# A change to a kernel

A Trainium2 kernel in raw Bass. Each change is traced through the code before it is run; then its result is given, and at the end why.

## The inputs

The reference program's inputs, by name, type and shape:

~~~text
x: float32 [8, 512, 256]
ctx_1024: float32 [8, 1024, 256]
L0_xattn_cos: float32 [1024, 32]
L0_xattn_sin: float32 [1024, 32]
L0_xattn_ln_lat_g: float32 [256]
L0_xattn_ln_lat_b: float32 [256]
L0_xattn_ln_ctx_g: float32 [256]
L0_xattn_ln_ctx_b: float32 [256]
L0_xattn_Wq: float32 [256, 1024]
L0_xattn_Wkv: float32 [256, 2048]
L0_xattn_Wo: float32 [1024, 256]
L0_xattn_bo: float32 [256]
L0_ffn_shared_up: float32 [1, 256, 1024]
L0_ffn_shared_down: float32 [1, 1024, 256]
L0_ffn_routed_up: float32 [8, 256, 1024]
L0_ffn_routed_down: float32 [8, 1024, 256]
L0_ffn_router_w: float32 [256, 8]
~~~

## The kernel

This version passes the check below. Parts that the changes do not touch are left out, as marked.

~~~python
from contextlib import ExitStack
from dataclasses import dataclass
import math
import concourse.bass as bass
from concourse import mybir
F32 = mybir.dt.float32
F32R = mybir.dt.float32r
I32 = mybir.dt.int32
ALU = mybir.AluOpType
ACT = mybir.ActivationFunctionType
AX = mybir.AxisListType
P = 128
# ... lines 13 to 17 left out
class Shapes:
    def __init__(self, x, ctx, cos, Wq, routed_up):
# ... lines 20 to 24 left out
        self.KD = self.D // P
        self.QT = self.N // P
        self.KT = self.S // P
# ... lines 28 to 34 left out
        assert 2 * self.HD == P and self.KD == 2 and self.N == 512 and self.KT == 8 and self.PAIRS == 8
def prepare(nc, sh, es, mem, x, ctx_in, cos, sin, lat_g, lat_b, ctx_g, ctx_b, Wq, Wkv, Wo, wpack, keep):
    KD, KT, QT, PAIRS, D, N = sh.KD, sh.KT, sh.QT, sh.PAIRS, sh.D, sh.N
    HS = sh.S // 2
    HD2 = sh.HD // 2
    free = [0]
    def sb(name, shape, at=None, dt=F32):
# ... lines 42 to 47 left out
    def sem(name):
        return es.enter_context(nc.semaphore(name))
    ident, tabs, wo, ones, gb = (keep[n] for n in ("ident", "tabs", "wo", "ones", "gb"))
    w_all, wv, ctx_all, lats = (keep[n] for n in ("w_all", "wv", "ctx_all", "lats"))
    cosT, sinT = tabs[:, 0], tabs[:, 1]
    ctxs = [ctx_all[:, h] for h in range(2)]
    AT = dict(k_two=0, k_rope=2048, x_raw=4096, probs=7168, k_two_split=13312, o=15360, o6=18432, x_all=25088, v1=30208,
              whole=32256, xn_T=33280, den_sb=34304)
    trig4 = sb("trig4", [P, 2, KT, 4, HD2], AT["k_two"])
    trig = sb("trig", [P, 2, KT, HD2], AT["k_rope"])
    xfull = sb("xfull0", [P, KD, N], AT["x_raw"])
    w_raw = sb("w_raw", [P, KD, 2, sh.INNER], AT["probs"])
    ctx = sb("ctx0", [P, KT, D], AT["k_two_split"])
# ... lines 61 to 64 left out
    wv_raw = sb("wv_raw", [P, KD, sh.INNER], AT["v1"])
    w_two = sb("w_two", [P, 2, 2, KD, P], AT["whole"], F32R)
    xn = sb("xn0", [P, QT, D], AT["xn_T"])
    neg_half = sb("neg_half", [P, KT], AT["den_sb"])
    stats, mv, r, ve, shift = (sb("stats0", [P, KT, 6]), sb("mv0", [P, KT, 2]), sb("r0", [P, KT]), sb("ve0", [P, KT]),
                               sb("shift0", [P, KT]))
# ... lines 71 to 74 left out
    s_trig, s_gb, s_wo = sem("s_trig"), sem("s_gb"), sem("s_wo")
    s_win, s_wrest, s_wvin = sem("s_win"), sem("s_wrest"), sem("s_wvin")
    s_cc, s_const = sem("s_cc"), sem("s_const")
    s_trig4, s_tabT, s_tab = sem("s_trig4"), sem("s_tabT"), sem("s_tab")
    s_hi, s_lo = sem("s_hi"), sem("s_lo")
    s_hirest, s_lorest, s_wvhi, s_wvlo = sem("s_hirest"), sem("s_lorest"), sem("s_wvhi"), sem("s_wvlo")
    s_wout = sem("s_wout")
    s_cin, s_x0in = sem("s_cin"), sem("s_x0in")
    s_cstat, s_cvar, s_crstd, s_cshift = sem("s_cstat"), sem("s_cvar"), sem("s_crstd"), sem("s_cshift")
    s_cnorm, s_cnormv = sem("s_cnorm"), sem("s_cnormv")
    s_xstat, s_xvar, s_xrstd, s_xnorm = sem("s_xstat"), sem("s_xvar"), sem("s_xrstd"), sem("s_xnorm")
    s_ctr, s_xtr = sem("s_ctr"), sem("s_xtr")
    s_cwhole, s_cfull, s_clo = sem("s_cwhole"), sem("s_cfull"), sem("s_clo")
    s_xfull, s_lats = sem("s_xfull"), sem("s_lats")
    raw = w_raw[:].rearrange("p k t (c n) -> p c t k n", n=P)
    BY_ACT, BY_DVE = (0, 2, 4), (1, 3, 5, 6, 7)
    def wv_part(a, k):
        return wv[:, :, a, k].rearrange("p d (h n) -> p d h n", n=P)
    def wv_whole(k):
        return wv_raw[:, k].rearrange("p (d h n) -> p d h n", h=2, n=P)
# ... lines 95 to 102 stand in the diff
        W = [ap.rearrange("(k p) n -> p k n", p=P) for ap in (Wkv[:, 0:sh.INNER], Wq)]
        for t in range(2):
            sp.dma_start(w_raw[:, :, t, 0:2 * P], W[t][:, :, 0:2 * P]).then_inc(s_win, 16)
        sp.dma_start(xt[:], x[0].rearrange("(p t) d -> p t d", p=P)).then_inc(s_x0in, 16)
        with nc.allow_non_contiguous_dma(reason="four vectors of 256 values"):
            for n, ap in enumerate((ctx_g, ctx_b, lat_g, lat_b)):
                sp.dma_start(gb[:, n], ap.rearrange("(k p) -> p k", p=P)).then_inc(s_gb, 16)
        sp.dma_start(wv_raw[:], Wkv[:, sh.INNER:].rearrange("(k p) n -> p k n", p=P)).then_inc(s_wvin, 16)
        for t in range(2):
            sp.dma_start(w_raw[:, :, t, 2 * P:], W[t][:, :, 2 * P:]).then_inc(s_wrest, 16)
        sp.dma_start(wo[:], Wo.rearrange("(c p) n -> p c n", p=P)).then_inc(s_wo, 16)
        to = wpack.rearrange("c p n -> p c n")
        sp.wait_ge(s_lo, KD)
        sp.dma_start(to[:, 0:2], w_all[:].rearrange("p c t a k n -> p c (t a k n)").bitcast(F32)).then_inc(s_wout, 16)
    def copy_weights(sp, i, free, signal):
        sp.wait_ge(s_wout, 16)
        sp.wait_ge(*free)
        sp.wait_ge(s_lorest, (KD, 3 * KD)[i])
        sp.dma_start(w_all[:, i].bitcast(F32), (w_two[:], w_five[:, 0])[i].bitcast(F32)).then_inc(signal, 16)
    def store_weights(sp):
        to = wpack.rearrange("c p n -> p c n")
        sp.dma_start(to[:, 2], w_two[:].rearrange("p t a k n -> p (t a k n)").bitcast(F32)).then_inc(s_wout, 16)
        sp.dma_start(to[:, 3:], w_five[:].rearrange("p c t a k n -> p c (t a k n)").bitcast(F32)).then_inc(s_wout, 16)
    def gpsimd(pool):
        pool.memset(ident[:], 0.0).then_inc(s_cc, 1)
        pool.memset(neg_half[:], -0.5)
        pool.memset(ones[:], 1.0)
        pool.wait_ge(s_cc, 1)
        pool.affine_select(out=ident[:], in_=ident[:], compare_op=ALU.not_equal, fill=1.0, base=0,
                           pattern=[[-1, P]], channel_multiplier=1).then_inc(s_cc, 1)
        pool.wait_ge(s_cc, 2)
        pool.memset(keep["zero"][:], 0.0).then_inc(s_const, 1)
    def gpsimd_low(pool):
        pool.wait_ge(s_const, 1)
        pool.wait_ge(s_cvar, 1)
        pool.tensor_tensor(r[:], ve[:], neg_half[:], ALU.pow).then_inc(s_crstd, 1)
        pool.wait_ge(s_xvar, 1)
# ... lines 140 to 146 stand in the diff
            v.wait_ge(s_stat, 2 * at + 1)
            v.memset(var[:], EPS)
            for t in range(tiles):
                last = v.bn_aggr(m[:, t], st[:, t])
            last.then_inc(s_stat, 1)
            v.wait_ge(s_stat, 2 * at + 2)
            v.tensor_tensor(var[:], m[:, :, 1], var[:], ALU.add).then_inc(s_var, 1)
        def apply(dst, src):
            for t in range(QT):
                last = v.tensor_scalar(dst[:, t], src[:, t], xmv[:, t, 0:1], xr[:, t:t + 1], ALU.subtract, ALU.mult)
            last.then_inc(s_xnorm, 1)
        def moments_of(src):
# ... lines 159 to 170 stand in the diff
        last.then_inc(s_cstat, 1)
        aggregate(stats, mv, ve, KT, s_cstat, s_cvar, 0)
        v.wait_ge(s_x0in, 16)
        moments_of(xt)
        aggregate(xstats, xmv, xve, QT, s_xstat, s_xvar, 0)
        v.wait_ge(s_crstd, 1)
        v.scalar_tensor_tensor(shift[:], mv[:, :, 0], -1.0, r[:], ALU.mult, ALU.mult).then_inc(s_cshift, 1)
        for t in BY_DVE:
            v.tensor_scalar(ctx[:, t], ctx[:, t], mv[:, t, 0:1], r[:, t:t + 1], ALU.subtract, ALU.mult).then_inc(s_cnormv, 1)
        for k in range(KD):
            v.wait_ge(s_hi, k + 1)
            v.tensor_tensor(w_all[:, :, :, 1, k], raw[:, 0:2, :, k], w_all[:, :, :, 0, k].bitcast(F32), ALU.subtract).then_inc(s_lo, 1)
        v.wait_ge(s_gb, 64)
        for k in range(KD):
            v.wait_ge(s_cfull, k + 1)
            v.tensor_scalar(full[0][:, k], tp[k][:].rearrange("p a b -> p (a b)"), gb[:, 0, k:k + 1], gb[:, 1, k:k + 1],
                            ALU.mult, ALU.add).then_inc(s_cwhole, 1)
        for h in range(2):
            if h == 0:
# ... lines 190 to 203 left out
    def vector_rest(v, n, m):
        for i, (whole, high, low) in enumerate(rest_parts()):
            if n <= i < m:
                v.wait_ge(s_hirest, i + 1)
                v.tensor_tensor(low, whole, high.bitcast(F32), ALU.subtract).then_inc(s_lorest, 1)
    def vector_x(v):
        v.wait_ge(s_xrstd, 2)
        for t in range(QT):
            last = v.tensor_scalar(xt[:, t], xn[:, t], xmv[:, t, 0:1], xr[:, t:t + 1], ALU.subtract, ALU.mult)
# ... lines 213 to 216 left out
    def tensor(pe):
        pe.wait_ge(s_const, 1)
        for n in range(2):
            pe.wait_ge(s_trig4, n + 1)
            for k in range(KT):
                last = pe.transpose(tp[4 + 2 * n + k // 4][:, k % 4], trig4[:, n, k].rearrange("p r d -> p (r d)"), ident[:])
# ... lines 223 to 230 left out
        pe.wait_ge(s_lo, KD)
        pe.wait_ge(s_tab, 2)
    def tensor_x(pe):
        pe.wait_ge(s_xnorm, 2)
        for k in range(KD):
            for j in range(4):
                last = pe.transpose(tp[4 + k][:, j], xt[:, j, k * P:(k + 1) * P], ident[:])
            last.then_inc(s_xtr, 1)
    def scale_shift(act, out, src, n, k):
        return act.activation(out, src[:].rearrange("p a b -> p (a b)"), ACT.Identity, bias=gb[:, n + 1, k:k + 1],
                              scale=gb[:, n, k:k + 1])
    def scalar(act):
        for n, ap in enumerate((cos, sin)):
            act.dma_start(trig[:, n], ap.rearrange("(p t) d -> p t d", p=P)).then_inc(s_trig, 16)
        def table(n, dst):
            act.wait_ge(s_tabT, n + 1)
            for k in range(2):
                last = act.activation(dst[:, 512 * k:512 * k + 512], tp[4 + 2 * n + k][:].rearrange("p a b -> p (a b)"), ACT.Copy)
            last.then_inc(s_tab, 1)
# ... lines 250 to 263 stand in the diff
                act.wait_ge(s_ctr, 2 * half + k + 1)
                last = scale_shift(act, ctxs[half][:, 0, k], tp[2 * half + k], 0, k)
                if half == 1:
                    last = scale_shift(act, full[half][:, k], tp[2 * half + k], 0, k)
                last.then_inc(s_cfull, 1)
        for k in range(KD):
            wv_high(k)
    def scalar_rest(act, n, m):
        for i, (whole, high, low) in enumerate(rest_parts()):
            if n <= i < m:
                act.wait_ge(s_wrest, 32)
                act.activation(high, whole, ACT.Copy).then_inc(s_hirest, 1)
    def scalar_x(act, k):
        act.wait_ge(s_xtr, k + 1)
        scale_shift(act, xfull[:, k], tp[4 + k], 2, k)
        scale_shift(act, lats[:, 0, k], tp[4 + k], 2, k).then_inc(s_xfull, 1)
# ... lines 280 to 286 stand in the diff
        return mem.enter_context(nc.sbuf_tensor(name, shape, dt))
    def ps(name, shape, dt=F32):
        return es.enter_context(nc.psum_tensor(name, shape, dt))
    def sem(name):
        return es.enter_context(nc.semaphore(name))
    ident, tabs, wo, ones, logits, gb = (keep[n] for n in ("ident", "tabs", "wo", "ones", "logits", "gb"))
    w_all, wv, ctx_all, lats = (keep[n] for n in ("w_all", "wv", "ctx_all", "lats"))
    cosT, sinT = tabs[:, 0], tabs[:, 1]
    w, ctxs = [w_all[:, i] for i in range(2)], [ctx_all[:, h] for h in range(2)]
    LAST = B - 1
    STEPS = KT
    PROBS = 4
    DUOS = PAIRS // 2
    VBANKS = KT // 2
    HALF = PAIRS // 2
    FIRST_HALF, SECOND_HALF = [(0, "k", 0), (0, "k", 1), (0, "v", 0)], [(1, "v", 1), (1, "q", 0)]
    IN_FIRST = {1: [(0, "c", 0)], 2: [(0, "c", 1)], 3: [(0, "x", 0)], 4: [(0, "c", 2)], 6: [(0, "t", 0)], 7: [(0, "t", 1)]}
    IN_SECOND = {3: [(1, "x", 1)], 4: [(1, "c", 3)]}
    AT_END = {1: [(1, "y", 2)], 2: [(1, "y", 3)], 6: [(1, "y", 0)], 7: [(1, "y", 1)]}
    PLAN = [FIRST_HALF + IN_FIRST.get(p, []) + SECOND_HALF[:1] + IN_SECOND.get(p, []) + SECOND_HALF[1:] + AT_END.get(p, [])
# ... lines 307 to 353 left out
    v0 = sb("v_nat0", [P, KT, 2 * P])
    probs = sb("probs", [P, PROBS, 2, N])
# ... lines 356 to 366 left out
    v1 = sb("v_nat1", [P, KT, 2 * P])
    v_nat = [v0, v1]
# ... lines 369 to 371 left out
    sizes = dict(wv=math.prod(wv.shape[1:]), ctx_all=math.prod(ctx_all.shape[1:]), lats=math.prod(lats.shape[1:]),
                 w_all=math.prod(w_all.shape[1:]), tabs=2 * S, wo=PAIRS * D, k_two=2 * S, k_rope=S, ctx_raw=QT * D, x_raw=QT * D,
                 v0=KT * 2 * P, probs=PROBS * 2 * N, k_split=4 * S, o=PAIRS * N, q_all=5 * N, sums=6 * N, x_all=3 * QT * D,
                 stage=4 * N, v1=KT * 2 * P, whole=2 * N, xn_T=KD * N)
# ... lines 376 to 384 left out
    sum_ps = ps("sum_ps", [P, 2, N])
# ... lines 386 to 412 left out
    s_zeroed = sem("s_zeroed")
# ... lines 414 to 430 left out
    def sync(sp, shared_weights, first_rows):
# ... lines 432 to 442 left out
        prep["sync"](sp)
        with nc.allow_non_contiguous_dma(reason="one row to all partitions"):
            sp.dma_start(bo_bc[:], bo.rearrange("(a n) -> a n", a=1).broadcast_to((P, D))).then_inc(s_bo, 16)
# ... lines 446 to 457 left out
        def store_stage(b, kind, n, at):
# ... lines 459 to 461 left out
            elif kind == "x":
# ... lines 463 to 475 left out
        def spread_rden(n):
# ... lines 477 to 479 left out
            for head in range(2):
                row = rden_d[2 * head:2 * head + 2].rearrange("(a c) n -> a (c n)", a=1)
                sp.dma_start(rden[64 * head:64 * head + 64], row.broadcast_to((64, N))).then_inc(s_rden, 16)
# ... lines 483 to 485 left out
        for i in range(2):
            sp.wait_ge(s_projout, FIRST_USES.index(("k", i, 1)) + 1)
            exchange((k_two, prep["k1_two"])[i], (s_swap, s_swap1)[i])
        sp.wait_ge(prep["lats"], 1)
        load_x_raw(1)
        for i in range(2):
            prep["copy_weights"](sp, i, (s_proj, FIRST_USES.index(("q", i, 0)) + 1), s_w[i])
        prep["store_weights"](sp)
        def slot(b, p):
# ... lines 495 to 501 left out
            if p == 0:
                sp.wait_ge(*prep["wout"])
# ... lines 504 to 533 left out
                    sp.wait_ge(s_proj, uses_before(b, p) + nth(b, p, "q", 0) + 1)
                    shared_weights()
            if last(b) and p == PAIRS - 2:
                sp.wait_ge(s_rope, B * PAIRS)
                first_rows()
            stores(p, 0)
        batches(sp, slot)
        def finish():
            store_norm(LAST, B + 1, LAST * NORMS + 2)
            for k in range(KD):
                store_stage(B, "t", k, 2 + k)
        return finish
    def gpsimd(pool):
        flat = xs.rearrange("r d -> (r d)").rearrange("(c p z) -> c p z", p=P, z=ZERO)
        PARTS = flat.shape[0] // B
        assert PARTS * B == flat.shape[0] and PARTS <= PAIRS
        prep["gpsimd"](pool)
        pool.memset(neg_half[:], -0.5)
        pool.memset(p_sum[1], 1.0)
        pool.memset(u_sb[0], 0.0)
# ... lines 554 to 560 stand in the diff
            pool.wait_ge(s_w[i], 16)
        pool.memset(x_out, 0.0).then_inc(s_zeroed, 1)
        pool.wait_ge(s_zeroed, 2)
        def rstd(i, n):
            pool.wait_ge(s_nvar, n)
            pool.tensor_tensor(n_rstd[i][:], n_var[i][:], neg_half[:], ALU.pow).then_inc(s_nrstd, 1)
        def slot(b, p):
            if p < PARTS:
                pool.dma_start(flat[b * PARTS + p], keep["zero"][:]).then_inc(s_zero, 16)
            if last(b):
                if p == NORMS - 1:
                    rstd(NORMS - 1, result_norm(b))
            elif p < NORMS:
                rstd(p, b * NORMS + (p + 1))
        batches(pool, slot)
        def last_rstd():
            rstd(NORMS - 1, LAST * NORMS + 2)
        def zeroed():
            pool.wait_ge(s_zero, 16 * flat.shape[0])
        return dict(last_rstd=last_rstd, zeroed=zeroed)
    def tensor(pe):
        pe.sem_inc(s_pv, PROBS - 2)
        def products(out, stationary, moving):
            n = 0
            for k in range(KD):
# ... lines 586 to 605 left out
        def project_out(y, to):
            pairs, i = ((0, HALF) if y < 2 else (HALF, PAIRS)), y % 2
            for p in range(*pairs):
                for t in range(2):
                    last = pe.matmul(proj[to][:, 256 * t:256 * t + 256], o[:, p, (2 * i + t) * P:(2 * i + t + 1) * P],
                                     wo[:, p], start=p == pairs[0] and t == 0, stop=p == pairs[1] - 1, skip_group_check=True)
            last.then_inc(s_proj, 1)
        prep["tensor"](pe)
        for at, (kind, i, n) in enumerate(FIRST_USES):
            if at >= 2:
                pe.wait_ge(s_projout, at - 1)
            if kind == "k":
                pe.wait_ge(prep["clo"], n + 1)
                project(i, at % 2, 0, ctxs[n])
            elif kind == "q":
                pe.wait_ge(prep["lats"], 1)
                project(i, at % 2, 1, lats)
            else:
                pe.wait_ge(prep["wvlo"], KD)
                project_v(0, n, at % 2)
            if at == 3:
                prep["tensor_x"](pe)
        pe.wait_ge(s_rw, 16)
        pe.wait_ge(s_zeroed, 1)
        pe.wait_ge(prep["lats"], 1)
        pe.matmul(sum_ps[:, 1], v1[:, STEPS - 1, 0:P], probs[:, PROBS - 1, 0], start=True, stop=False, skip_group_check=True)
        def transpose_rows(src, k, to, normed):
            pe.wait_ge(s_normed, normed)
            for t in range(QT):
                last = pe.transpose(proj[to][:, t * P:(t + 1) * P], src[:, t, k * P:(k + 1) * P], ident[:])
            last.then_inc(s_proj, 1)
        def route(copied, to):
            pe.wait_ge(s_projout, copied)
            for t in range(QT):
                for k in range(KD):
                    last = pe.matmul(to[:, t * E:(t + 1) * E], xn_T[:, k, t * P:(t + 1) * P], rw[:, k],
                                     start=k == 0, stop=k == KD - 1)
            last.then_inc(s_lg, 1)
        def weigh_tile(p, j):
            for head in range(2):
                cols = P * (p % 2) + 64 * head
                last = pe.matmul(sum_ps[64 * head:64 * head + 64, p % 2], v_nat[p // 2 % 2][:, j, cols:cols + 64],
                                 probs[:, j % PROBS, head], start=j == 0, stop=j == STEPS - 1, skip_group_check=True)
            last.then_inc(s_pv, 1)
        def slot(b, p):
            G = p * STEPS
            before_p = (p - 1) % PAIRS
            def scores_of(j):
# ... lines 654 to 656 left out
                pe.wait_ge(s_exp, b * (PAIRS * STEPS) + (G + j + 1))
                score(p % 2, j)
            def projections(half):
                if p == PAIRS - 1 and half == 1:
                    pe.wait_ge(s_dencp, b * PAIRS + (p + 2))
                    route(act_before(b, p, nth(b, p, "t", 1) + 1), sum_ps[:, before_p % 2])
                for i, (at, kind, n) in enumerate(plan(b, p)):
# ... lines 664 to 671 left out
                        pe.wait_ge(s_lat, b * 16 + 16)
                    one_back = plan(b, p)[i - 1] if i >= 1 else plan_before(b, p)[-1]
                    pe.wait_ge(s_projout, act_before(b, p, i) - (one_back[1] != "y"))
                    if (plan(b, p)[i - 2] if i >= 2 else plan_before(b, p)[i - 2])[1] == "y":
                        pe.wait_ge(s_yev, y_before(b, p) + (2 if i >= 2 else 1))
                    if kind == "c":
                        transpose_rows(ctx_raw, n % 2, to, b * NORMS + (1 if n < 2 else 4))
                    elif kind == "x":
                        transpose_rows(x_raw, n, to, b * NORMS + 3)
                    elif kind == "t":
                        transpose_rows(xn, n, to, result_norm(b))
                    elif kind == "y":
                        if p == 1:
                            pe.wait_ge(*prep["wo"])
                        pe.wait_ge(s_o, b * PAIRS + (p + 2))
                        project_out(n, to)
                    elif kind == "v":
                        project_v((p // 2 + 1) % DUOS, 2 * (p % 2) + n, to)
                    else:
                        project(p % 2, to, 0 if kind == "k" else 1, ctxs[n] if kind == "k" else lats)
            def weigh_two_of_before():
                pe.wait_ge(s_clip, b * (PAIRS * STEPS) + (G + 2))
                for j in (STEPS - 2, STEPS - 1):
                    weigh_tile(before_p, j)
            def weigh_two(j):
                pe.wait_ge(s_clip, b * (PAIRS * STEPS) + (G + j + 4))
                if j == 0:
                    pe.wait_ge(s_projout, act_before(b, p))
                    pe.wait_ge(s_dencp, b * PAIRS + (p + 1))
                    if p == 0:
                        pe.wait_ge(s_lgout, b + 1)
                for t in (j, j + 1):
                    weigh_tile(p, t)
            def sums_of_before():
                pe.wait_ge(s_add, b * (PAIRS * STEPS) + (G + PROBS))
                pe.wait_ge(s_u, b * PAIRS + (p + 2))
                for c in range(4):
                    last = pe.matmul(sum_ps[32 * c:32 * c + 32, before_p % 2, 0:N // 2], ones[:, 0:32],
                                     p_sum[before_p % 2][:, c // 2, (N // 2) * (c % 2):(N // 2) * (c % 2) + N // 2],
                                     start=True, stop=True)
                last.then_inc(s_den, 1)
            for half in range(2):
                j = 4 * half
                scores_of(j)
# ... lines 716 to 727 left out
        def last_sums():
            pe.wait_ge(s_clip, B * (PAIRS * STEPS) + 2)
            for j in (STEPS - 2, STEPS - 1):
                weigh_tile(PAIRS - 1, j)
            pe.wait_ge(s_add, B * (PAIRS * STEPS) + PROBS)
            pe.wait_ge(s_dencp, B * PAIRS + 1)
            pe.wait_ge(s_lgout, B + 1)
            for head in range(2):
                last = pe.matmul(sum_ps[64 * head:64 * head + 64, 0], ones[:], p_sum[(PAIRS - 1) % 2][:, head], start=True, stop=True)
# ... lines 737 to 750 left out
    def scalar(act, split_weights):
# ... lines 752 to 755 left out
        def exponentiate(j):
            act.activation(probs[:, j % PROBS], scores[j % 2][:], ACT.Exp, scale=float(HD) ** -0.5).then_inc(s_exp, 1)
        def copy_k(half, src, to=kT):
            act.activation(to[:, 512 * half:512 * half + 512], proj[src][:], ACT.Copy).then_inc(s_projout, 1)
        def copy_q(i, src):
            act.activation(q_split[i][:, 0], proj[src][:], ACT.Copy).then_inc(s_qhi, 1)
            act.activation(qT[:], proj[src][:], ACT.Copy).then_inc(s_projout, 1)
        def copy_v(i, vbank, src):
            act.activation(v_nat[i][:, 2 * vbank:2 * vbank + 2].rearrange("p t n -> p (t n)"),
                           proj[src][:], ACT.Copy).then_inc(s_projout, 1)
        def high_k(i):
            act.activation(k_split[i][:, 0], k_rope[:], ACT.Copy).then_inc(s_khi, 1)
        prep["scalar"](act)
        for at, (kind, i, n) in enumerate(FIRST_USES):
            if (kind, i) == ("q", 0):
                act.wait_ge(s_rope, 1)
                high_k(0)
            act.wait_ge(s_proj, at + 1)
            if kind == "k":
                copy_k(n, at % 2, (kT, prep["k1_two"][:, 0])[i])
            elif kind == "q":
                if i == 1:
                    act.wait_ge(s_qlo, 1)
# ... lines 779 to 789 stand in the diff
            if kind == "t":
                act.activation(xn_T[:, n], proj[src][:], ACT.Copy)
                act.activation(stage[i][:, 0], proj[src][:], ACT.Copy).then_inc(s_projout, 1)
            else:
                m, k = (0, n % 2) if kind == "c" else (2, n)
                how = dict(bias=gb[:, m + 1, k:k + 1], scale=gb[:, m, k:k + 1])
                act.activation(whole[i], proj[src][:], ACT.Identity, **how)
                act.activation(stage[i][:, 0], proj[src][:], ACT.Identity, **how).then_inc(s_projout, 1)
        def normalize(dst, src, i, n):
            act.wait_ge(s_nshift, n)
            for t in range(QT):
                last = act.activation(dst[:, t], src[:, t], ACT.Identity, bias=n_shift[i][:, t:t + 1], scale=n_rstd[i][:, t:t + 1])
            last.then_inc(s_normed, 1)
        def copy_logits(to, n, src):
            act.wait_ge(s_lg, n)
            act.activation(logits[:, bass.ds(to * QT, QT)], src[:, 0:QT * E].rearrange("p (t e) -> p t e", e=E),
                           ACT.Copy).then_inc(s_lgout, 1)
        def copy_values(p):
            act.activation(u_sb[p % 2], sum_ps[:, p % 2], ACT.Copy).then_inc(s_u, 1)
        def slot(b, p):
            first, G = uses_before(b, p), p * STEPS
            before_p = (p - 1) % PAIRS
            def exps(*tiles):
                for t in tiles:
# ... lines 814 to 819 stand in the diff
                    if at != half or kind not in kinds:
                        continue
                    act.wait_ge(s_proj, first + i + 1)
                    if kind == "k":
                        if n == 0:
                            act.wait_ge(s_rope, b * PAIRS + (p + 2))
                        copy_k(n, bank(b, p, i))
                        if n == 0:
                            high_of_next()
                    elif kind == "q":
                        act.wait_ge(s_qlo, b * PAIRS + (p + 2))
                        act.wait_ge(s_scores, b * (PAIRS * STEPS) + (G + STEPS))
                        copy_q(p % 2, bank(b, p, i))
                    elif kind in "cxt":
                        if p == 1:
                            act.wait_ge(*prep["wout"])
                        at = stage_no(b, kind, n)
                        to_stage(kind, n, bank(b, p, i), at, 4 * b + at // 2)
                    else:
                        if n == 0:
                            act.wait_ge(s_pv, b * (PAIRS * STEPS) + (G + PROBS - 2))
                        copy_v((p // 2 + 1) % 2, 2 * (p % 2) + n, bank(b, p, i))
            def high_of_next():
                act.wait_ge(s_rope, b * PAIRS + (p + 2))
                act.wait_ge(s_scores, b * (PAIRS * STEPS) + (G + 2))
# ... lines 845 to 852 left out
            act.wait_ge(s_pv, b * (PAIRS * STEPS) + (G + PROBS))
# ... lines 854 to 858 left out
            act.activation(den_sb[:], sum_ps[:, before_p % 2, 0:N // 2], ACT.Copy).then_inc(s_dencp, 1)
            exps(4, 5)
            evict(1, "vcxt")
            if p == PAIRS - 1:
                copy_logits((b + (B - 1)) % B, b + 1, sum_ps[:, before_p % 2])
# ... lines 864 to 877 left out
        def last_values():
            act.wait_ge(s_pv, B * (PAIRS * STEPS) + PROBS)
# ... lines 880 to 892 left out
    def vector(v, split_weights):
        v.sem_inc(s_add, PROBS)
        v.sem_inc(s_clip, 2)
        v.sem_inc(s_o, 1)
        def clip_two(j):
            pr = probs[:, j % PROBS:j % PROBS + 2]
            v.tensor_scalar(pr, pr, EXP_LO, EXP_HI, ALU.max, ALU.min).then_inc(s_clip, 2)
        def times_cos(two=k_two):
            v.tensor_tensor(k_rope[:], two[:, 0], cosT, ALU.mult).then_inc(s_cos, 1)
        def times_sin(two=k_two):
            v.tensor_tensor(two[:, 1], two[:, 1], sinT, ALU.mult).then_inc(s_sin, 1)
# ... lines 904 to 906 left out
            v.tensor_tensor(k_split[i][:, 1], k_rope[:], k_split[i][:, 0].bitcast(F32), ALU.subtract).then_inc(s_klo, 1)
        def low_q(i):
            v.tensor_tensor(q_split[i][:, 1], qT[:], q_split[i][:, 0].bitcast(F32), ALU.subtract).then_inc(s_qlo, 1)
        prep["vector"](v)
        for i, two in enumerate((k_two, prep["k1_two"])):
            v.wait_ge(s_projout, FIRST_USES.index(("k", i, 1)) + 1)
            if i == 1:
                v.wait_ge(s_klo, 1)
            times_cos(two)
            if i == 0:
                prep["vector_x"](v)
                prep["vector_wv"](v)
            v.wait_ge((s_swap, s_swap1)[i], 64)
            times_sin(two)
            v.wait_ge(s_sin, i + 1)
            v.wait_ge(s_cos, i + 1)
            add_rope(two)
            if i == 0:
                prep["vector_lats"](v)
                v.wait_ge(s_khi, 1)
# ... lines 927 to 934 stand in the diff
                last = v.bn_stats(n_stats[:, t], src[:, t])
            last.then_inc(s_nstat, 1)
            v.wait_ge(s_nstat, 2 * m - 1)
            v.memset(n_var[i][:], EPS)
            for t in range(QT):
                last = v.bn_aggr(n_mv[i][:, t], n_stats[:, t])
            last.then_inc(s_nstat, 1)
            v.wait_ge(s_nstat, 2 * m)
            v.tensor_tensor(n_var[i][:], n_mv[i][:, :, 1], n_var[i][:], ALU.add).then_inc(s_nvar, 1)
        def norm_shift(i, m):
            v.wait_ge(s_nrstd, m)
            v.scalar_tensor_tensor(n_shift[i][:], n_mv[i][:, :, 0], -1.0, n_rstd[i][:], ALU.mult, ALU.mult).then_inc(s_nshift, 1)
        def low_stage(kind, n, at, copied):
            v.wait_ge(s_projout, copied)
            src = xn_T[:, n] if kind == "t" else whole[at % 2]
            v.tensor_tensor(stage[at % 2][:, 1], src, stage[at % 2][:, 0].bitcast(F32), ALU.subtract).then_inc(s_lo, 1)
        def add_norm(m, normed):
            v.wait_ge(s_normed, normed)
            v.tensor_tensor(x_out, x_out, xn, ALU.add).then_inc(s_start, 1)
# ... lines 954 to 958 left out
        def slot(b, p):
            n, G = b * PAIRS, p * STEPS
            def clip(j):
                v.wait_ge(s_exp, b * (PAIRS * STEPS) + (G + j + 4))
# ... lines 963 to 967 left out
            def next_moments():
                if p in (0, 3):
                    v.wait_ge(s_craw, 32 * b + (16 if p == 0 else 32))
                elif p == 1:
                    v.wait_ge(s_xraw, 16 * b + 16)
                elif p == 2:
# ... lines 974 to 977 left out
            def add_up(j):
                g = b * (PAIRS * STEPS) + (G + j + 1)
                to = p_sum[p % 2]
                v.wait_ge(s_clip, g + 2)
                if j == 1:
                    v.wait_ge(s_dencp, n + (p + 1))
                    v.tensor_tensor(to, probs[:, 0], probs[:, 1], ALU.add).then_inc(s_add, 2)
                else:
                    v.wait_ge(s_add, g - 1 + PROBS)
                    v.tensor_tensor(to, to, probs[:, j % PROBS], ALU.add).then_inc(s_add, 1)
            def multiply_out():
# ... lines 989 to 995 left out
                v.tensor_tensor(o[:, q], u_sb[p % 2], rden[:], ALU.mult).then_inc(s_o, 1)
            clip(0)
            add_up(1)
            if not (last(b) and p == PAIRS - 1):
                v.wait_ge(s_projout, act_before(b, p))
                v.wait_ge(s_scores, b * (PAIRS * STEPS) + (G + 2))
# ... lines 1002 to 1017 left out
            if not last(b) or p < PAIRS - 2:
                v.wait_ge(s_projout, act_before(b, p, 2))
                v.wait_ge(s_klo, n + (p + 2))
                times_cos()
            clip(4)
            if p == NORMS - 1 or p < NORMS and not last(b):
                norm_shift(p, result_norm(b) if p == NORMS - 1 else b * NORMS + (p + 1))
            add_up(4)
            add_up(5)
            v.wait_ge(s_denb, 16 * PAIRS * b + 16 * (p + 1))
            v.wait_ge(s_denc, 16 * PAIRS * b + 16 * (p + 1))
            v.reciprocal(rden8[:], den8[:]).then_inc(s_recip, 1)
            if not last(b) or p < PAIRS - 2:
                v.wait_ge(s_swap, 64 * PAIRS * b + 64 * (p + 2))
                times_sin()
                v.wait_ge(s_sin, n + (p + 3))
                v.wait_ge(s_cos, n + (p + 3))
                add_rope()
            low_stages(p, 0)
            if p == NORMS:
                v.wait_ge(s_xin, b * 16 + 16)
                v.tensor_tensor(x_in, x_in, bo_bc[:].unsqueeze(1).broadcast_to((P, QT, D)), ALU.add).then_inc(s_bias, 1)
            if p == 1:
                v.wait_ge(s_zeroed, 2)
            if p in Y_SLOT:
                i = nth(b, p, "y", Y_SLOT[p])
                v.wait_ge(s_proj, uses_before(b, p) + i + 1)
                v.wait_ge(s_yev, y_before(b, p) + 1)
                if Y_SLOT[p] == 0:
                    v.wait_ge(s_bias, b + 1)
                    v.wait_ge(s_out, 16 * b + 16)
                out_part(Y_SLOT[p], bank(b, p, i))
            if last(b) and p == PAIRS - 2:
                split_weights(v, 1)
            if last(b) and p == PAIRS - 1:
                split_weights(v, 3)
                split_weights(v, 4)
            clip(6)
            add_up(6)
            add_up(7)
        batches(v, slot)
        def last_sums():
            v.wait_ge(s_rden, 32 * PAIRS * B + 32)
            v.wait_ge(s_u, B * PAIRS + 1)
            v.tensor_tensor(o[:, PAIRS - 2], u_sb[(PAIRS - 2) % 2], rden[:], ALU.mult).then_inc(s_o, 1)
            v.wait_ge(s_den, B * PAIRS + 1)
            v.wait_ge(s_o, B * PAIRS + 2)
            v.reciprocal(rden[:], sum_ps[:, 0]).then_inc(s_last, 1)
            v.wait_ge(s_last, 1)
            v.wait_ge(s_u, B * PAIRS + 2)
            v.tensor_tensor(o[:, PAIRS - 1], u_sb[(PAIRS - 1) % 2], rden[:], ALU.mult).then_inc(s_o, 1)
# ... lines 1069 to 1080 left out
    done = dict(
        proj=(s_proj, uses_before(B, 0) + 2 + KD), out=(s_out, 16 * (B + 1)), xn=(s_xnout, 16 * (B + 2)),
        stage=[(s, 16 * (4 * LAST + 3)) for s in s_stage], klo=(s_klo, B * PAIRS), craw=(s_craw, 16 * (2 * LAST + 1)),
        xraw=(s_xraw, 16 * B), pv=(s_pv, B * PAIRS * STEPS + PROBS), scores=(s_scores, B * PAIRS * STEPS), exp=(s_exp, B * PAIRS * STEPS + 2),
        add=(s_add, B * PAIRS * STEPS + PROBS), u=(s_u, B * PAIRS + 2), last=(s_last, 1), o=(s_o, B * PAIRS + 3),
        v0=(s_pv, (B * PAIRS - 2) * STEPS + PROBS), lo=(s_lo, LAST * len(STAGED) + 4),
# ... lines 1087 to 1089 left out
    return dict(sync=sync, gpsimd=gpsimd, tensor=tensor, scalar=scalar, vector=vector, sizes=sizes, psum=(scores, sum_ps, proj), done=done,
# ... lines 1091 to 1105 left out
def expert_tables(sh, sb):
    QT, NT, ROUTED = sh.QT, sh.B * sh.QT, sh.BIG + sh.SMALL
# ... lines 1108 to 1111 left out
def experts(nc, sh, es, mem, att, start, xn_d, xnT, xs, ys, shared_up, shared_down, routed_up, routed_down, out, ident, logits, tables):
    KD, QT, D, B, N, E, F = sh.KD, sh.QT, sh.D, sh.B, sh.N, sh.E, sh.F
    U, UNITS, BIG, SMALL, DW = sh.U, sh.UNITS, sh.BIG, sh.SMALL, sh.DW
    FT = F // P
    NT = B * QT
# ... lines 1117 to 1122 left out
    def sem(name):
        return es.enter_context(nc.semaphore(name))
# ... lines 1125 to 1133 left out
    AT = att["sizes"]
# ... lines 1135 to 1145 left out
    raw[1] = over(AT["probs"], ("raw10", [P, KD * F]), ("raw11", [P, KD * F]))
# ... lines 1147 to 1151 left out
    acc0, acc1 = over(AT["v1"], ("acc0", [P, QT, D]), ("acc1", [P, QT, D]))
# ... lines 1153 to 1156 left out
    scores, sum_ps, proj = att["psum"]
# ... lines 1158 to 1174 left out
    probs = routing([NT, E])
# ... lines 1176 to 1193 left out
    yp = sum_ps[:].rearrange("p h (t d) -> p (h t) d", d=D)
# ... lines 1195 to 1250 left out
        last = [small(SMALL // 2 - 1, 0), small(SMALL // 2 - 1, 1), small(SMALL // 2, 0), late(0), late(1), None, None]
# ... lines 1252 to 1274 left out
    def split_shared(which, eng, n):
# ... lines 1276 to 1279 left out
        whole, to = raw[0][m][:, 512 * q:512 * q + 1024], (up, down)[m][0]
        high, low = to[:, 0, 512 * q:512 * q + 1024], to[:, 1, 512 * q:512 * q + 1024]
        if which == "high":
            if c % 4 == 0:
                eng.wait_ge((s_rawup, s_rawdown)[m][0], 16)
            eng.activation(high, whole, ACT.Copy).then_inc(s_whi, 2)
# ... lines 1286 to 1436 left out
    def tensor(pe, tail):
# ... lines 1438 to 1459 left out
        def down_product(t, f):
            pe.wait_ge(s_hlo, t.c0 + (f + 1))
            if f == 0:
# ... lines 1463 to 1466 left out
                elif t.batch == 0:
# ... lines 1468 to 1471 left out
            for h in range(2 if t.half else 1):
                g = 2 * f + h if t.half else f
                for q in range(QT // 2 if t.half else QT):
                    at = U * h + q * P
                    for n, (hpart, wp) in enumerate(((0, 0), (1, 0), (0, 1))):
                        last = pe.matmul(yp[:, q], hs[:, hpart, at:at + P], down[t.wu][:, wp, g * D:(g + 1) * D],
                                         start=g == 0 and n == 0 and q % 2 == 0, stop=g == FT - 1 and n == 2, skip_group_check=True)
# ... lines 1479 to 1496 left out
        def body(t, n, m):
# ... lines 1498 to 1515 left out
            elif n is not None:
# ... lines 1517 to 1524 left out
    def scalar(act, tail):
        def high_weights(u, wu, c, wide):
            n, q = c // 4, c % 4
            act.activation((up, down)[n][wu][:, 0, 512 * q:512 * (q + wide)], raw[u][n][:, 512 * q:512 * (q + wide)],
                           ACT.Copy).then_inc(s_whi, wide)
# ... lines 1530 to 1538 left out
        def body(t, n, m):
            wide = 2 if t.half else 1
            for f in range(2, t.steps + (2 if n is not None else 0)):
# ... lines 1542 to 1552 left out
                if t.batch == 0 and f == 7:
                    act.wait_ge(s_maxed, 1)
                    act.activation(probs, probs, ACT.Exp).then_inc(s_re, 1)
# ... lines 1556 to 1568 left out
            if t.batch is None:
# ... lines 1570 to 1575 left out
                act.activation(y_sb[t.u][:, 0:q], yp[:, 0:q], ACT.Copy).then_inc(s_y, 1)
        tiles(act, body)
    def vector(v, tail):
# ... lines 1579 to 1593 left out
        def over_e(ap):
            return ap.unsqueeze(2).broadcast_to((P, NT, E))
# ... lines 1596 to 1605 left out
        v.tensor_tensor(probs, logits[:], over_e(mx), ALU.subtract).then_inc(s_maxed, 1)
        v.wait_ge(s_re, 1)
        then(v.tensor_reduce(tot, probs, AX.X, ALU.add))
        then(v.reciprocal(rtot, tot))
        then(v.tensor_tensor(probs, probs, over_e(rtot), ALU.mult))
        shared_sum(shared(0))
        v.wait_ge(s_const, 1)
        e_bc = e_less[:].unsqueeze(1).broadcast_to((P, NT, E))
        for n in range(2):
            src = probs if n == 0 else below
            then(v.tensor_reduce(gate[n][:], src, AX.X, ALU.max))
            then(v.tensor_tensor(tmp, src, over_e(gate[n][:]), ALU.is_equal))
            then(v.tensor_tensor(tmp, tmp, e_bc, ALU.mult))
            then(v.tensor_reduce(best[n], tmp, AX.X, ALU.min))
            then(v.tensor_tensor(sel[n], over_e(best[n]), e_bc, ALU.is_equal))
            if n == 0:
                then(v.scalar_tensor_tensor(below, sel[0], -2.0, probs, ALU.mult, ALU.add))
# ... lines 1623 to 1628 left out
        then(v.tensor_tensor_scan(run.rearrange(flat), ones_e, counts_et.rearrange(flat), 0.0, ALU.mult, ALU.add))
        v.tensor_copy(count[:, 0:1], run[:, 0, NT - 1:NT])
        then(v.tensor_tensor(count[:, 1:E], run[:, 1:E, NT - 1], run[:, 0:E - 1, NT - 1], ALU.subtract))
        def steps_below(dst, to, n):
            then(v.tensor_tensor(many[:, :, 0:n], count.unsqueeze(2).broadcast_to((P, E, n)), to, ALU.is_gt))
            then(v.tensor_reduce(dst, many[:, :, 0:n], AX.X, ALU.add))
        def scan(dst, src):
            then(v.tensor_tensor_scan(dst, ones_e[:, 0:E], src, 0.0, ALU.mult, ALU.add))
# ... lines 1637 to 1639 left out
        then(v.tensor_scalar(base, u_at, float(U), None, ALU.mult))
        then(v.tensor_tensor(base[:, 1:E], base[:, 1:E], run[:, 0:E - 1, NT - 1], ALU.subtract))
        then(v.tensor_tensor(run, run, counts_et, ALU.subtract))
        then(v.tensor_tensor(run, run, base.unsqueeze(2).broadcast_to((P, E, NT)), ALU.add))
        then(v.tensor_tensor(pos, rank_ps[0].rearrange("p (t e) -> p t e", e=E),
                             run.rearrange("p e t -> p t e"), ALU.add))
        for n in range(2):
            then(v.tensor_tensor(tmp, sel[n], pos, ALU.mult))
# ... lines 1648 to 1656 left out
        def tables(part):
            if part == 0:
# ... lines 1659 to 1661 left out
                then(v.tensor_scalar(taken, t_at, -1.0, float(BIG), ALU.mult, ALU.add))
                then(v.scalar_tensor_tensor(taken, taken, 0.0, twos, ALU.max, ALU.min))
                then(v.scalar_tensor_tensor(rest, taken, -2.0, units, ALU.mult, ALU.add))
            if part == 1:
                scan(s_end, rest)
                then(v.tensor_tensor(s_at, s_end, rest, ALU.subtract))
                then(v.scalar_tensor_tensor(big_a, t_at, -2.0, u_at, ALU.mult, ALU.add))
                then(v.scalar_tensor_tensor(small_a, taken, 2.0, u_at, ALU.mult, ALU.add))
                then(v.tensor_tensor(small_a, small_a, s_at, ALU.subtract))
                then(v.tensor_scalar(small_a, small_a, -float(LIFT), None, ALU.add))
            if part in (2, 3):
                lo, n, no, at, end, unit = ((0, BIG, big_no, t_at, t_end, big_a), (BIG, SMALL, small_no, s_at, s_end, small_a))[part - 2]
                own, own2 = hit[:, lo:lo + n], hit2[:, lo:lo + n]
                def each(ap):
                    return ap.unsqueeze(1).broadcast_to((P, n, E))
                then(v.tensor_tensor(own, each(at), no, ALU.is_le))
                then(v.tensor_tensor(own2, each(end), no, ALU.is_gt))
                then(v.tensor_tensor(own, own, own2, ALU.mult))
                then(v.tensor_tensor(own2, own, each(unit), ALU.mult))
                then(v.tensor_reduce(tile_u[:, lo:lo + n], own2, AX.X, ALU.add))
                then(v.tensor_tensor(own2, own, each(e_less[:]), ALU.mult))
                then(v.tensor_reduce(tile_e[:, lo:lo + n], own2, AX.X, ALU.min))
            if part == 4:
                then(v.scalar_tensor_tensor(tile_u[:, 0:BIG], big_no[:, :, 0], 2.0, tile_u[:, 0:BIG], ALU.mult, ALU.add))
                then(v.tensor_tensor(tile_u[:, BIG:], tile_u[:, BIG:], small_no[:, :, 0], ALU.add))
                then(v.tensor_scalar(tile_u[:, BIG:], tile_u[:, BIG:], float(LIFT), float(UNITS), ALU.add, ALU.min))
                then(v.tensor_scalar(tile_at[:], tile_u[:], float(U), None, ALU.mult))
# ... lines 1689 to 1712 left out
        def address(n):
# ... lines 1714 to 1716 left out
            v.scalar_tensor_tensor(aside[:, 0:q], mine, 0.0, spare[:, 0:q], ALU.is_equal, ALU.mult)
# ... lines 1718 to 1720 left out
        def combine(b, n):
# ... lines 1722 to 1727 left out
            for t in range(QT):
                q = b * QT + t
                last = v.scalar_tensor_tensor(acc[b][:, t], gat[b % GATS][:, t, n], gate[n][:, q:q + 1], acc[b][:, t], ALU.mult, ALU.add)
# ... lines 1731 to 1766 left out
def build(nc, x, ctx_1024, cos, sin, lat_g, lat_b, ctx_g, ctx_b, Wq, Wkv, Wo, bo,
          shared_up, shared_down, routed_up, routed_down, router_w, out):
    sh = Shapes(x, ctx_1024, cos, Wq, routed_up)
    KD, PAIRS, B, N, D = sh.KD, sh.PAIRS, sh.B, sh.N, sh.D
# ... lines 1771 to 1782 left out
    with ExitStack() as es:
        def sb(name, shape, dt=F32):
            return es.enter_context(nc.sbuf_tensor(name, shape, dt))
# ... lines 1786 to 1789 left out
        with ExitStack() as mem:
# ... lines 1791 to 1795 left out
            with ExitStack() as first:
                prep = prepare(nc, sh, es, first, x, ctx_1024, cos, sin, lat_g, lat_b, ctx_g, ctx_b, Wq, Wkv, Wo, wpack, keep)
            att = attention(nc, sh, es, mem, prep, x, ctx_1024, bo, router_w, wpack, ctxT, latT, start, xn_d, xnT, xs, den_d, rden_d, keep)
# ... lines 1799 to 1833 left out
~~~

## The check

Each version is built for the chip and then run in the instruction-level simulator with its race detector on. The run must end, and the outputs must be finite and agree with the reference within bounds. A version can fail by a data race, a semaphore race, a deadlock, NaN or inf, wrong values, a read of memory that it has not written, or a refusal by the build. The simulator fills memory that was never written with NaN and refuses most reads of bytes that still belong to an earlier tile.

## Change 1, to the kernel above

~~~diff
--- before.py
+++ after.py
@@ -95,8 +95,8 @@
     def rest_parts():
         for k in range(KD):
             yield raw[:, 2, :, k], w_two[:, :, 0, k], w_two[:, :, 1, k]
-        for t in range(2):
-            for k in range(KD):
+        for k in range(KD):
+            for t in range(2):
                 yield raw[:, 3:, t, k], w_five[:, :, t, 0, k], w_five[:, :, t, 1, k]
     def sync(sp):
         sp.dma_start(ctx[:], ctx_in[0].rearrange("(p t) d -> p t d", p=P)).then_inc(s_cin, 16)
@@ -140,7 +140,6 @@
         pool.tensor_tensor(xr[:], xve[:], neg_half[:, 0:QT], ALU.pow).then_inc(s_xrstd, 1)
         pool.wait_ge(s_xvar, 2)
         pool.tensor_tensor(xr[:], xve[:], neg_half[:, 0:QT], ALU.pow).then_inc(s_xrstd, 1)
-        pool.wait_ge(s_lorest, 3 * KD)
         pool.wait_ge(s_wvlo, KD)
     def vector(v):
         def aggregate(st, m, var, tiles, s_stat, s_var, at):
@@ -159,12 +158,6 @@
             for t in range(QT):
                 last = v.bn_stats(xstats[:, t], src[:, t])
             last.then_inc(s_xstat, 1)
-        v.wait_ge(s_trig, 32)
-        for n in range(2):
-            for q in range(4):
-                sign = -1.0 if n == 1 and q % 2 == 0 else 1.0
-                last = v.tensor_scalar(trig4[:, n, :, q], trig[:, n], sign, None, ALU.mult)
-            last.then_inc(s_trig4, 1)
         v.wait_ge(s_cin, 16)
         for t in range(KT):
             last = v.bn_stats(stats[:, t], ctx[:, t])
@@ -250,14 +243,19 @@
         def wv_high(k):
             act.wait_ge(s_wvin, 16)
             act.activation(wv_part(0, k), wv_whole(k), ACT.Copy).then_inc(s_wvhi, 1)
-        table(0, cosT)
+        act.wait_ge(s_trig, 32)
+        act.activation(trig4[:, 0], trig[:, 0].unsqueeze(2).broadcast_to((P, KT, 4, HD2)), ACT.Copy).then_inc(s_trig4, 1)
+        for q, sign in ((0, -1.0), (1, 1.0)):
+            last = act.activation(trig4[:, 1, :, q::2], trig[:, 1].unsqueeze(2).broadcast_to((P, KT, 2, HD2)), ACT.Copy, scale=sign)
+        last.then_inc(s_trig4, 1)
         act.wait_ge(s_win, 32)
         for k in range(KD):
             act.activation(w_all[:, :, :, 0, k], raw[:, 0:2, :, k], ACT.Copy).then_inc(s_hi, 1)
-        table(1, sinT)
         act.wait_ge(s_cshift, 1)
         for j in BY_ACT:
             act.activation(ctx[:, j], ctx[:, j], ACT.Identity, bias=shift[:, j:j + 1], scale=r[:, j:j + 1]).then_inc(s_cnorm, 1)
+        table(0, cosT)
+        table(1, sinT)
         act.wait_ge(s_gb, 64)
         for half in range(2):
             for k in range(KD):
@@ -280,7 +278,7 @@
     return dict(sync=sync, store_weights=store_weights, gpsimd=gpsimd, gpsimd_low=gpsimd_low, vector=vector, vector_x=vector_x,
                 vector_lats=vector_lats, vector_wv=vector_wv, vector_rest=vector_rest, copy_weights=copy_weights, tensor=tensor, tensor_x=tensor_x, scalar=scalar, scalar_rest=scalar_rest, scalar_x=scalar_x,
                 w_two=w_two, w_five=w_five, k1_two=k1_two, clo=s_clo, lats=s_lats, wvlo=s_wvlo, wout=(s_wout, 48), wo=(s_wo, 16),
-                lorest=(s_lorest, 3 * KD))
+                lorest=s_lorest)
 def attention(nc, sh, es, mem, prep, x, ctx_in, bo, router_w, wpack, ctxT, latT, start, xn_d, xnT, xs, den_d, rden_d, keep):
     KD, KT, QT, PAIRS, D, B, N, S, HD, E = sh.KD, sh.KT, sh.QT, sh.PAIRS, sh.D, sh.B, sh.N, sh.S, sh.HD, sh.E
     def sb(name, shape, dt=F32):
@@ -554,7 +552,6 @@
         pool.memset(rden[:], 1.0)
         pool.memset(o[:, HALF:PAIRS - 2], 0.0)
         prep["gpsimd_low"](pool)
-        pool.memset(probs[:, STEPS - 2 - PROBS:], 0.0)
         pool.memset(v1[:, STEPS - 2:], 0.0).then_inc(s_zeroed, 1)
         pool.wait_ge(*prep["wout"])
         for i in range(2):
@@ -779,11 +776,14 @@
                 copy_q(i, at % 2)
             else:
                 copy_v(0, n, at % 2)
+            if at == 0:
+                prep["scalar_rest"](act, 0, KD)
+            elif at < 4:
+                prep["scalar_rest"](act, at + 1, at + 2)
             if at == 3:
                 for k in range(KD):
                     prep["scalar_x"](act, k)
-            if at in (5, 7):
-                prep["scalar_rest"](act, *((0, KD) if at == 5 else (KD, 3 * KD)))
+                prep["scalar_rest"](act, 5, 6)
         def to_stage(kind, n, src, at, before):
             i = at % 2
             act.wait_ge(s_stage[i], 16 * before + 16)
@@ -814,6 +814,8 @@
                     act.wait_ge(s_scores, b * (PAIRS * STEPS) + (G + t + 1))
                     act.wait_ge(s_pv, b * (PAIRS * STEPS) + (G + t + 1))
                     act.wait_ge(s_add, b * (PAIRS * STEPS) + (G + t + 1))
+                    if p == 0 and t < PROBS:
+                        act.wait_ge(prep["lorest"], KD + 1 + t)
                     exponentiate(t)
             def evict(half, kinds):
                 for i, (at, kind, n) in enumerate(plan(b, p)):
@@ -927,8 +929,7 @@
                 low_k(0)
                 v.wait_ge(s_projout, FIRST_USES.index(("q", 0, 0)) + 1)
                 low_q(0)
-                prep["vector_rest"](v, 0, KD)
-        prep["vector_rest"](v, KD, 3 * KD)
+                prep["vector_rest"](v, 0, 3 * KD)
         v.wait_ge(s_bo, 16)
         def moments(src, i, m):
             for t in range(QT):
~~~

### Trace

1. The hunks, in order.
   - `rest_parts`: the last four parts now run k outer, t inner (`raw`, `w_five`).
   - `gpsimd_low`: loses the wait on `s_lorest`.
   - Prep `vector`: loses the `s_trig` wait and the eight `trig4` writes.
   - Prep `scalar`: gains that wait and three activations into `trig4`. Both `table` calls move behind the `ctx` normalisation.
   - The dict returns the bare `s_lorest`.
   - Attention `gpsimd`: loses the memset of `probs[:, 2:]`.
   - Attention `scalar`: `scalar_rest` is spread over at = 0 to 3, and `exps` gains a wait on `lorest` for p == 0, t < 4.
   - Attention `vector`: one `vector_rest(v, 0, 3 * KD)` stands in the loop's `i == 0` branch, after `low_q(0)`.

2. Part order against the new wait. `w_raw` is [P, 2, 2, 1024] at 7168, 4096 words; `probs` has 4·2·512 = 4096 words, and the layout by sizes puts it at the same 7168. Element (k, t, n) lies at 2048k + 1024t + n, so probs slot s is exactly (k, t) = (s // 2, s % 2). The parts are 0 and 1 (c = 2, each k, both t), then 2 + 2k + t = 2 + s for columns 384 to 1023 of slot s. Slot s is therefore free once s + 3 low parts are done. The wait is `KD + 1 + t`: 3, 4, 5, 6 for t = 0 to 3. The old order would have broken slots 1 and 2; the new one matches. Columns 0 to 255 are read earlier by the vector queue (`s_lo`), ahead of any `s_lorest` increment.

3. Does every part run once on both engines? Scalar does (0,2) at at = 0, then (2,3), (3,4), (4,5) at at = 1, 2, 3, and (5,6) after `scalar_x`: 0 to 5. Vector runs 0 to 5 in one call, waiting `s_hirest` i + 1. The final `s_lorest` is 6, which meets the copies' waits of 2 and 6 and the exps' 6. Later batches find 6 already reached.

4. Earlier writes of `w_two` and `w_five`. `w_two` fills 32256 to 33280. `w_five` needs 5·2·2·2·128 = 5120 words; its declaration is left out, but 25088 to 30208 (x_all to v1) is exactly that. `wv_raw` ends at 32256 and `xn` starts at 33280, so no printed early tile shares `w_two`. `whole` is overwritten only after `prep["wout"]`, and `x_out` is zeroed after the same wait.

5. The `trig4` activations. `trig[:, n]` is [P, 8, HD2]; unsqueezed and broadcast it is [P, 8, 4, HD2], the shape of `trig4[:, 0]`. `q::2` from 0 selects q = 0, 2 with -1, from 1 selects q = 1, 3 with +1, as the removed loop did. ACT reads and writes SBUF. Both trig DMAs share `s_trig`, and the wait is for the full 32, which the Trainium skill requires before the data counts as landed. `trig` shares bytes with `k_rope`: the vector's `times_cos` first waits `s_projout` 2, signalled by scalar copies queued after these reads.

6. Can moving the tables close a cycle? PE transposes `trig4` into tp[4..7] first, needing only `s_const` and `s_trig4`. Vector reaches `s_cshift` after `s_cin`, `s_x0in` and the pool's `s_crstd`, none of which waits on a table. Scalar's `s_hi` comes before its `s_cshift` wait, and vector waits `s_hi` after issuing `s_cshift`. Scalar then runs the tables, which need `s_tabT` from PE, and then `s_cfull`. No engine in this chain waits on something behind its own signal. Tables read tp[4..7] while context transposes use tp[0..3]: separate banks. `tensor_x` writes tp[4 + k] behind `s_tab` 2.

7. Does the one `vector_rest` call stall anything? In the loop's i = 1 pass vector waits `s_swap1`; `sync` issues that exchange before `copy_weights`, so sync is not stuck on `s_lorest` at that point. Scalar's parts precede its slots, vector's low parts precede its slots, and the new exps wait is met without any exp.

8. The removed memset. Who reads probs slots 2 and 3 before the first exp writes them? The PE does, twice: `pe.matmul(sum_ps[:, 1], v1[:, STEPS - 1, 0:P], probs[:, PROBS - 1, 0], ...)`, and in slot (0, 0) `weigh_two_of_before`, tiles 6 and 7, j % 4 = 2 and 3. The latter's `s_clip` wait of 2 is met by vector's opening `sem_inc`. The bytes now hold raw weights. Every word was written by the `s_win` and `s_wrest` DMAs, so none is unwritten or NaN. The other operand is `v1[:, 6:]`, since before_p = 7 gives 7 // 2 % 2 = 1, zeroed by the pool under `s_zeroed` 1. Finite times zero is zero, the same sum as before.

9. Is that read ordered after the DMAs? PE no longer gets this from the pool's `s_lorest` wait. Scalar waits `s_wrest` 32 after its at = 0 copy and before its at = 1 copy; PE at at = 3 waits `s_projout` 2, which is the at = 1 copy. So the DMAs are done before either matmul. The other accesses at that time, scalar high and vector low, are reads.

10. Is it ordered before the exp writes? `s_pv` starts at 2; exp t = 2 waits 3 and t = 3 waits 4, which tiles 6 and 7 signal. The preliminary matmul precedes both on PE, whose matmuls complete in program order by the Trainium skill's TensorE page. Slots 0 and 1 have no early PE reader.

11. Could the read be refused because the bytes were written as `w_raw` and read as `probs`? `w_raw` belongs to the `first` stack, which closes before attention allocates. These are plain allocations at fixed addresses with no slot hand-over in the instruction stream, and the bytes are written. The Trainium skill does not say how such a name change is treated. This remains the one open risk.

12. `prep["lorest"]` changes from a tuple to a semaphore. The only printed user is the new exps line, which passes it with its own count. An unseen starred use cannot be judged.

13. `v1`'s memset still waits `s_wvlo`, so `wv_raw` is consumed first. The pool's other memsets, that of `x_out` apart, precede `gpsimd_low` and are unaffected.

14. Weighing. The riskiest new access is the PE read of probs slots 2 and 3 holding weights; it closes by zeroed `v1`, `s_projout` 2 behind `s_wrest` 32, and the `s_pv` waits. The exp overwrite closes by `act.wait_ge(prep["lorest"], KD + 1 + t)`. The forecast is a pass, with a refused read under the new name as the main alternative.

Verdict before the run: it passes the check (chance of passing: 70 in 100).

### Result

The version read memory that it had not written, or went out of bounds.

~~~text
RuntimeError: Attempt to read data for sbuf tensor probs (id: 63) accessed memory that's potentially conflicting with
  - w_raw (line 47, 
~~~

## Trying a fix

Step 11 names this refusal as its open risk: the bytes of `probs` still belong to `w_raw` (line 47; the message is cut there). Step 8's PE reads of slots 2 and 3 are the likely readers. They need the removed memset back, behind `s_lorest` 3 * KD, for any batch loop.

~~~diff
--- before.py
+++ after.py
@@ -553,4 +553,6 @@
         pool.memset(o[:, HALF:PAIRS - 2], 0.0)
         prep["gpsimd_low"](pool)
+        pool.wait_ge(prep["lorest"], 3 * KD)
+        pool.memset(probs[:, STEPS - 2 - PROBS:], 0.0)
         pool.memset(v1[:, STEPS - 2:], 0.0).then_inc(s_zeroed, 1)
         pool.wait_ge(*prep["wout"])
~~~

The memset makes slots 2 and 3 written `probs` bytes before `s_zeroed` 1 releases the PE. Count 6 of `s_lorest` puts it after all high and low reads of `w_raw`, and the `s_pv` waits put exps 2 and 3 after the PE reads. All six parts are produced before any engine needs `s_zeroed`, so no cycle appears. A fault hidden behind this one, in the moved tables or the spread parts, is the remaining risk. Chance of passing: 85 in 100.

The patched version passed the check.

The run confirms that the restored memset ends the refusal; it was not run on a chip. The patch only quiets the check: by the code the sums are the same with and without the memset. It takes back the removal of two Pool lines: `s_zeroed` 1 waits for all six low parts again. All four new exp waits become redundant, because each exp waits for a score, and PE issues every score after its wait for `s_zeroed` 1.

"All six parts are produced before any engine needs `s_zeroed`" is false: PE may wait there first; no part depends on it. "for any batch loop" is unproven: only batch 0 needs the memset.

## Why change 1 failed

The rule comes from the check's own text: most reads are refused while the bytes still belong to an earlier tensor, whatever finite values they hold. Before the change, `pool.memset(probs[:, STEPS - 2 - PROBS:], 0.0)` gave slots 2 and 3 their first write under the new name. It stood behind the `s_lorest` wait and ahead of the `v1` memset that signals `s_zeroed` 1.

The first refused read is likely that of `pe.matmul(sum_ps[:, 1], v1[:, STEPS - 1, 0:P], probs[:, PROBS - 1, 0], ...)`, which takes slot 3 alone. Tiles 6 and 7 of `weigh_two_of_before` take slots 2 and 3 after it.

By the code only the checker objects: the slots hold finite weights, landed before the read (`s_wrest` 32, then `s_projout` 2), and are multiplied by zeroed `v1[:, 6:]`.

The trace in hindsight. Step 11 saw the risk and weighed it wrongly. It asked whether bytes written as `w_raw` may be read as `probs`, then leaned on "These are plain allocations at fixed addresses with no slot hand-over in the instruction stream, and the bytes are written". It assumed that any earlier write suffices, and looked for the rule in the Trainium skill. The check's own text had it: the simulator "refuses most reads of bytes that still belong to an earlier tile".

Step 8 prepared the error. Its arithmetic and its value argument hold, but "none is unwritten" counts the weight DMAs as writes of `probs`. Asking which line writes slots 2 and 3 as `probs` before PE's first read gives none once the memset is gone.

The new part order in step 2 and the ordering in steps 9 and 10 recount correctly. Step 2's aside on the old order does not: there slot 2, (k, t) = (1, 0), is part 3 and free at a count of 4, below its wait of 5, so only slot 1 (part 4, free at 5, wait of 4) would have broken. Step 14 named the right alternative but ranked it below a pass.

To carry over. When a change removes a memset from a tensor laid over an older one, find the write under the new name that precedes each early read; finite leftover bytes multiplied by zero in a plain matmul still make this simulator refuse the read.
